# A change to a kernel

A Trainium2 kernel in raw Bass. Each change is traced through the code before it is run; then its result is given, and at the end why.

## The inputs

From the reference program:

~~~python
kernel_name = 'mk_seq_preln_d1_jaxref_r8_6cd500'
~~~

The reference program's inputs, by name, type and shape:

~~~text
L0_attn_x: float32 [4, 512, 256]
L0_attn_Wq: float32 [256, 256]
L0_attn_Wk: float32 [256, 256]
L0_attn_Wv: float32 [256, 256]
L0_attn_Wo: float32 [256, 256]
L0_attn_lq1: float32 [8]
L0_attn_lk1: float32 [8]
L0_attn_lq2: float32 [8]
L0_attn_lk2: float32 [8]
L0_ffn_router_weight: float32 [16, 256]
L0_ffn_e_bias: float32 [16]
L0_ffn_w_up: float32 [16, 256, 128]
L0_ffn_w_down: float32 [16, 128, 256]
L0_ffn_shared_up: float32 [256, 512]
L0_ffn_shared_down: float32 [512, 256]
~~~

## The kernel

This version passes the check below. Parts that the changes do not touch are left out, as marked.

~~~python
import math
from contextlib import ExitStack
from collections import namedtuple
import concourse.bass as bass
from concourse import mybir
F32 = mybir.dt.float32
F32R = mybir.dt.float32r
BF16 = mybir.dt.bfloat16
ALU = mybir.AluOpType
ACT = mybir.ActivationFunctionType
AX = mybir.AxisListType
P = 128
LAMBDA_INIT = 0.8 - 0.6 * math.exp(-0.3 * 12)
EPS = 1e-5
GROUPS = 4
# ... lines 16 to 23 left out
def allocator(nc, stack, where, block=""):
    def tensor(name, shape, dt=F32):
        where[name] = stack.enter_context(nc.sbuf_tensor(block + name, list(shape), dt))
# ... lines 27 to 33 left out
def chained(eng, semaphore, base=0):
    count = [0]
    def link(ins):
        count[0] += 1
        ins.then_inc(semaphore, 1)
        eng.wait_ge(semaphore, base + count[0])
    link.count = count
    return link
def stand(eng, passed):
    eng.sem_inc(passed, 1)
# ... lines 44 to 47 left out
def entries(buf, first, n):
    return buf[:, bass.ds(first, n), :]
def entry(buf, at):
    return entries(buf, at, 1).rearrange("p a s -> p (a s)")
def store_parts(sp, D, K, S, b):
    for m in range(D.KC):
        n = D.G // D.KC
        steps = slice(b * D.G + m * n, b * D.G + (m + 1) * n)
        for dst, at, low in ((S.q, 4 * b + m, 2), (S.k, 4 * b + D.KC + m, 1)):
            sp.dma_start(dst[steps, :, :, low].rearrange("g s r t -> (g s r) t").bitcast(F32),
                         K.part_l[:, at, :].bitcast(F32)).then_inc(K.parts_stored, 16)
            places = slice(0, 2) if low == 2 else slice(0, 3, 2)
            sp.dma_start(dst[steps, :, :, places].rearrange("g s r c t -> (g s r) c t").bitcast(F32),
                         K.part_h[:, at, :].bitcast(F32).unsqueeze(1).to_broadcast([P, 2, D.T])
                         ).then_inc(K.parts_stored, 16)
    sp.dma_start(S.v[b * D.G:(b + 1) * D.G].rearrange("g p w -> p g w"),
# ... lines 64 to 79 left out
def project(nc, D, K, S):
    B, T, E, TB, KC, G, HD, VD, VW = D.B, D.T, D.E, D.TB, D.KC, D.G, D.HD, D.VD, D.VW
    made = {}
    with ExitStack() as st:
# ... lines 84 to 91 left out
        tensor("std", [P, TB])
        tensor("rstd", [P, TB])
# ... lines 94 to 104 left out
        sems("passed lam_loaded eps_set ident_set ones_set masks_set rings_set w_high w_low table_in dve_step var_ready "
             "std_ready xn_ready xT_turned xTh_ready xTl_ready qk_done v_done ph_ready pl_ready "
             "v_copied lam_dot lam_exped")
        M = named(made)
        LN_STEPS = 2 * TB
# ... lines 110 to 132 left out
        def _(act):
# ... lines 134 to 140 left out
            def spread(b):
                act.wait_ge(M.var_ready, b + 1)
                act.activation(M.std[:, :], M.mv[:, :, 1], ACT.Sqrt, bias=K.eps_col[:, 0:1]
                               ).then_inc(M.std_ready, 1)
# ... lines 145 to 154 left out
            def values(b):
                act.wait_ge(M.v_done, b + 3)
                for t in range(TB):
                    act.copy(K.v_stage[:, bass.ds(b, 1), :, t, :, 0:VD].rearrange("p o g h d -> p (o g) h d"),
                             M.ps_v[t // 2][:, (t % 2) * E:(t % 2 + 1) * E].rearrange(
                                 "p (g h d) -> p g h d", g=G, d=VD)).then_inc(M.v_copied, 1)
# ... lines 161 to 180 left out
        def _(pool):
# ... lines 182 to 189 left out
            pool.affine_select(out=K.ident[:, :], in_=K.ident[:, :], pattern=[[-1, P]],
                               compare_op=ALU.is_equal, fill=0.0, base=0,
# ... lines 192 to 205 left out
            pool.affine_select(out=K.mask_b[:, :, :], in_=K.mask_b[:, :, :], pattern=[[0, 4], [1, P]],
                               compare_op=ALU.is_gt, fill=0.0, base=0,
                               channel_multiplier=-1).then_inc(M.masks_set, 1)
            pool.affine_select(out=K.ident_b[:, :], in_=K.ident_b[:, :], pattern=[[-1, P]],
                               compare_op=ALU.is_equal, fill=0.0, base=0,
# ... lines 211 to 215 left out
        def _(dve):
            def x_tile(b, t):
                return entry(M.x, b * TB + t)
            def norm(b):
                for t in range(TB):
                    if isinstance(b, int) and b == 0:
                        dve.wait_ge(x_loaded[t], 16)
                    dve.bn_stats(M.stats[:, t, :], x_tile(b, t)).then_inc(M.dve_step, 1)
                dve.wait_ge(M.dve_step, LN_STEPS * b + TB)
                stand(dve, M.passed)
                for t in range(TB):
                    dve.bn_aggr(M.mv[:, t, :], M.stats[:, t, :]).then_inc(
                        M.var_ready if t == TB - 1 else M.dve_step, 1)
                dve.wait_ge(M.std_ready, b + 1)
                dve.reciprocal(M.rstd[:, :], M.std[:, :]).then_inc(M.dve_step, 1)
                dve.wait_ge(M.dve_step, LN_STEPS * b + 2 * TB)
                dve.wait_ge(M.xT_turned, b + 1)
                for t in range(TB):
                    dve.tensor_scalar(M.xn[:, t, :], x_tile(b, t), M.mv[:, t, 0:1],
                                      M.rstd[:, t:t + 1], ALU.subtract, ALU.mult).then_inc(M.xn_ready, 1)
            def turned_low(b):
                for c in range(KC):
                    dve.wait_ge(M.xTh_ready, KC * b + c + 1)
                    at = KC * (b % 2) + c
                    dve.tensor_tensor(entry(M.xT_l, at), M.ps_t[c][:, :], entry(M.xT_h, at).bitcast(F32),
                                      ALU.subtract).then_inc(M.xTl_ready, 1)
            def parts_low(b):
                for c in range(4):
                    dve.wait_ge(M.ph_ready, 4 * b + c + 1)
                    dve.scalar_tensor_tensor(entry(K.part_l, 4 * b + c), M.ps_qk[c][:, :],
                                             D.SCALE if c < KC else 1.0,
                                             entry(K.part_h, 4 * b + c).bitcast(F32), ALU.mult,
                                             ALU.subtract).then_inc(M.pl_ready, 1)
            norm(0)
            for b in range(1, B):
                dve.wait_ge(x_loaded[TB - 1 + b], 16)
            turned_low(0)
            with dve.Fori(0, B - 1) as b:
                norm(b + 1)
                parts_low(b)
                turned_low(b + 1)
            parts_low(B - 1)
            link = chained(dve, M.dve_step, LN_STEPS * B)
            dve.wait_ge(M.lam_loaded, 64)
            pairs = M.lam_in[:, :, :].rearrange("p (a two) d -> p a two d", two=2)
            link(dve.tensor_tensor(M.lam_pr[:, :, :], pairs[:, :, 0, :], pairs[:, :, 1, :], ALU.mult))
            dve.tensor_reduce(M.lam_sum[:, :], M.lam_pr[:, :, :], AX.X, ALU.add).then_inc(M.lam_dot, 1)
            dve.wait_ge(M.lam_exped, 1)
            link(dve.tensor_tensor(K.neg_lam[:, :], M.lam_exp[:, 1:2], M.lam_exp[:, 0:1], ALU.subtract))
            link(dve.tensor_scalar(K.neg_lam[:, :], K.neg_lam[:, :], -LAMBDA_INIT, None, ALU.add))
        @block.tensor
        def _(pe):
            pe.wait_ge(M.ident_set, 2)
            def turn(b):
                pe.wait_ge(M.xTl_ready, KC * b + KC)
                for t in range(TB):
                    pe.wait_ge(M.xn_ready, TB * b + t + 1)
                    for c in range(KC):
                        ins = pe.transpose(M.ps_t[c][:, t * P:(t + 1) * P],
                                           M.xn[:, t, c * P:(c + 1) * P], K.ident[:, :])
                ins.then_inc(M.xT_turned, 1)
            def queries_keys(b, j):
                pe.wait_ge(M.xTl_ready, KC * b + 2 * KC)
                pe.wait_ge(M.pl_ready, 4 * b + 4)
                for part in range(4):
                    n, m = part // KC, part % KC
                    if m == 0:
                        pe.wait_ge(M.w_low, n + 1)
                    for c in range(KC):
                        ins = matmul3(pe, M.ps_qk[part][:, :],
                                      [w[:, n, c, m * P:(m + 1) * P] for w in (M.w_h, M.w_l)],
                                      [x[:, KC * j + c, :] for x in (M.xT_h, M.xT_l)],
                                      start=c == 0, stop=c == KC - 1)
                    ins.then_inc(M.qk_done, 1)
            def values(b, j):
                pe.wait_ge(M.w_low, 3)
                pe.wait_ge(M.v_copied, 4 * b + 4)
                for t in range(TB):
                    for c in range(KC):
                        ins = matmul3(pe, M.ps_v[t // 2][:, (t % 2) * E:(t % 2 + 1) * E],
                                      [x[:, KC * j + c, t * P:(t + 1) * P] for x in (M.xT_h, M.xT_l)],
                                      [w[:, 2, c, :] for w in (M.w_h, M.w_l)],
                                      start=c == 0, stop=c == KC - 1)
                ins.then_inc(M.v_done, 1)
            def pair(b, last=False):
                for j in range(2):
                    queries_keys(b + j, j)
                    if not (last and j == 1):
                        turn(b + j + 1)
                    values(b + j, j)
            turn(0)
            with pe.Fori(0, B // 2 - 1) as r:
                pair(2 * r)
            pair(B - 2, last=True)
def mix_tensors(D, tensor):
    H = D.G * 2 * D.TB
    tensor("square", [P, H, D.VD])
    tensor("mean_sq", [P, H])
    tensor("head_std", [P, H])
    tensor("head_rstd", [P, H])
    tensor("normed", [P, D.TB, D.E])
    tensor("stats", [P, D.TB, 6])
    tensor("mv", [P, D.TB, 2])
    tensor("std", [P, D.TB])
    tensor("rstd", [P, D.TB])
def heads_T(K, low, c):
# ... lines 322 to 330 stand in the diff
                   scale=1.0 / D.VD).then_inc(K.head_std_ready, 1)
def heads_high(act, D, K, M, b):
    act.wait_ge(K.heads_turned, b + 1)
    for c in range(D.KC):
        act.copy(heads_T(K, 0, c), M.ps_t[c][:, :]).then_inc(K.aTh_ready, 1)
def spread(act, D, K, M, b):
    act.wait_ge(K.var_ready, b + 1)
    act.activation(M.std[:, :], M.mv[:, :, 1], ACT.Sqrt, bias=K.eps_col[:, 0:1]
                   ).then_inc(K.std_ready, 1)
def rows_high(act, D, K, M, b):
    act.wait_ge(K.rows_turned, b + 2)
# ... lines 342 to 394 stand in the diff
def turn_heads(pe, D, K, M, b):
    pe.wait_ge(K.heads_normed, D.TB * b + D.TB)
    pe.wait_ge(K.y_ready, 2 * b + 2)
    turn(pe, D, K, M, K.heads_turned)
def turn_rows(pe, D, K, M, b):
    pe.wait_ge(K.rows_normed, D.TB * b + D.TB)
    turn(pe, D, K, M, K.rows_turned)
def turn(pe, D, K, M, semaphore):
    for c in range(D.KC):
        for t in range(D.TB):
            ins = pe.transpose(M.ps_t[c][:, t * P:(t + 1) * P],
                               M.normed[:, t, c * P:(c + 1) * P], K.ident[:, :])
    ins.then_inc(semaphore, 1)
def project_heads(pe, D, K, M, b):
    pe.wait_ge(K.aTl_ready, D.KC * b + D.KC)
    pe.wait_ge(K.comb_copied, b + 1)
    for t in range(D.TB):
        for c in range(D.KC):
            ins = matmul3(pe, M.ps_x[t // 2][:, (t % 2) * D.E:(t % 2 + 1) * D.E],
                          [heads_T(K, low, c)[:, t * P:(t + 1) * P] for low in range(2)],
                          [w[:, c, :] for w in (K.wo_h, K.wo_l)],
                          start=c == 0, stop=c == D.KC - 1)
    ins.then_inc(K.projected, 1)
def attend(nc, D, K, S):
    T, TB, VD, VW, SH, ROWS, HD, STEPS = D.T, D.TB, D.VD, D.VW, D.SH, D.ROWS, D.HD, D.STEPS
    RING, E, KC, NS, NX = D.RING, D.E, D.KC, D.NS, D.NX
    ROUNDS = STEPS // RING
    made = {}
    with ExitStack() as st:
        tensor, banks, sems = allocator(nc, st, made, "attend_")
        tensor("weights", [P, 2, 2 * E])
        tensor("m_rows", [2 * SH, 2, T], F32R)
        tensor("probs", [P, 5, 2, 512])
        tensor("pv_copy", [P, T])
        tensor("sums_pv", [P, 2, TB, SH, VW])
        tensor("recip", [P, 2, TB, 2, 2])
        tensor("first", [P, TB, 2, VD])
        tensor("second", [P, TB, 2, VD])
        tensor("neg_max", [P, TB, SH])
        tensor("neg_max2", [P, TB, 2, SH], F32R)
        made["ps_s"] = st.enter_context(nc.psum_tensor("ps_s", [P, 2, 2, 512], F32))
        banks("ps_m", 2)
        made["ps_t"] = made["ps_x"] = made["ps_m"]
        banks("ps_pv", 1)
        banks("ps_turn", 1)
        mix_tensors(D, tensor)
        weights_loaded = [st.enter_context(nc.semaphore(f"weights_loaded{j}")) for j in range(2)]
        m_loaded = [st.enter_context(nc.semaphore(f"m_loaded{j}")) for j in range(RING)]
        sems("passed pv_zeroed s_filled exp_done max_filled max_read max_step max_halves m_turned "
             "m_copied weights_high weights_low cut_done pv_stage pv_copied out_turned acc_stored recip_step recip_ready parts_ready mixed")
        M = named(made)
        def chunk(u):
            if u < 2:
                return [(n, 2 * u + n, 0, 0) for n in range(2)]
            if u < 4:
                return [(n, 2 * (u - 2) + n, kb, col) for n in range(2) for kb, col in ((1, 0), (3, 384))]
            return [(s // 2, s, 2, 256 * (s % 2)) for s in range(SH)]
        CHUNKS = 5
        WEIGHT_ROUNDS = NX // RING
        FILLS = [(3, [s]) for s in range(SH)] + [(2, [s]) for s in range(SH)] + [(1, [0, 1]), (1, [2, 3])] \
            + [(0, list(range(SH)))]
        NF = len(FILLS)
        block = st.enter_context(nc.Block())
        @block.sync
        def _(sp):
            def load_weights(n, j):
                sp.wait_ge(M.weights_low, n + 1)
                up, down = M.weights[:, j % 2, 0:E], M.weights[:, j % 2, E:2 * E]
                if isinstance(n, int):
                    sources = S.shared_up[:, n * P:(n + 1) * P], S.shared_down[n * P:(n + 1) * P, :]
                else:
                    e = bass.ds(n - NS, 1)
# ... lines 467 to 507 left out
        def _(pool):
# ... lines 509 to 511 left out
            pool.sem_inc(K.rows_turned, 1)
            def split_low(n, j):
                at = entry(K.ffn_h, n), entry(K.ffn_l, n)
                pool.wait_ge(M.weights_high, n + 1)
                pool.tensor_tensor(at[1], M.weights[:, j % 2, :], at[0].bitcast(F32), ALU.subtract
                                   ).then_inc(M.weights_low, 1)
            def cut(view):
                pool.affine_select(out=view, in_=view, pattern=[[0, SH], [1, P]], compare_op=ALU.is_ge,
                                   fill=0.0, base=0, channel_multiplier=-1).then_inc(M.cut_done, 1)
            def mix(i, j):
# ... lines 522 to 524 left out
                for n, o in enumerate((M.first, M.second)):
                    pool.tensor_tensor(o[:, :, :, :], pv[:, :, :, n, 0:VD],
                                       M.recip[:, j % 2, :, :, n].unsqueeze(3).to_broadcast([P, TB, 2, VD]),
                                       ALU.mult).then_inc(M.parts_ready, 1)
                pool.wait_ge(M.parts_ready, 2 * i + 2)
                pool.tensor_tensor(entry(K.attn, i), M.first[:, :, :, :].rearrange("p t h d -> p (t h d)"),
                                   M.second[:, :, :, :].rearrange("p t h d -> p (t h d)"), ALU.add
                                   ).then_inc(M.mixed, 1)
            def step(i, j, first=False, weights=True):
                pool.wait_ge(M.exp_done, CHUNKS * i + 2 + 2)
                stand(pool, M.passed)
                cut(M.probs[:, 0:2].rearrange("p u n q -> p (u n) q")[:, :, 0:P])
                pool.wait_ge(M.exp_done, CHUNKS * i + 4 + 2)
                stand(pool, M.passed)
# ... lines 539 to 542 left out
                stand(pool, M.passed)
                halves = M.probs[:, 4].rearrange("p n (a q) -> p (n a) q", a=2)
                cut(halves[:, :, 0:P])
# ... lines 546 to 557 left out
            for j in range(RING):
                step(STEPS - RING + j, j, weights=False)
                if j == 0:
                    square(pool, D, K, M, 0)
# ... lines 562 to 616 left out
        def _(dve):
# ... lines 618 to 620 left out
            def reduce(i, j, f, first=False):
                tile, heads = FILLS[f]
# ... lines 623 to 625 left out
                dve.tensor_reduce(M.neg_max[:, tile, heads[0]:heads[-1] + 1],
                                  M.ps_m[(NF * j + f) % 2][:, 0:len(heads) * (tile + 1) * P]
                                  .rearrange("p (s k) -> p s k", s=len(heads)),
                                  AX.X, ALU.max, negate=True).then_inc(M.max_read, 1)
            def halves(i, first=False):
# ... lines 631 to 638 left out
            def store(i, j):
# ... lines 640 to 647 left out
                dve.reciprocal(r.rearrange("p t h two -> p t (h two)"), M.sums_pv[:, j % 2, :, :, VD]
# ... lines 649 to 651 left out
                dve.tensor_scalar(odd, odd, K.neg_lam[:, 0:1], None, ALU.mult).then_inc(M.recip_ready, 1)
            def step(i, j, first=False, last=False):
                ahead = not (last and j >= RING - 2)
                if last and j == 2:
                    head_scale(dve, D, K, M, 0)
                    norm_heads(dve, D, K, M, 0)
# ... lines 658 to 662 left out
                if ahead:
                    halves(i + 2)
                if last and j == 1:
                    mean_square(dve, D, K, M, 0)
                if last and j == 2:
                    heads_low(dve, D, K, M, 0)
                if last and j == 3:
                    add_rows(dve, D, K, M, 0)
                    row_stats(dve, D, K, M, 0)
                    norm_rows(dve, D, K, M, 0)
            for i in range(2):
                for f in range(NF):
                    reduce(i, i, f, first=i == 0)
                halves(i, first=i == 0)
# ... lines 677 to 684 left out
            rows_low(dve, D, K, M, 0)
        @block.tensor
        def _(pe):
# ... lines 688 to 701 left out
            def maxima(i, j, f):
                tile, heads = FILLS[f]
# ... lines 704 to 706 left out
                for n, s in enumerate(heads):
# ... lines 708 to 710 left out
                diagonal = ps[:, 0:len(heads) * n_k].rearrange("p (s k) -> p s k", s=len(heads))
                pe.matmul(diagonal[:, :, n_k - P:n_k], K.ident_b[:, :], K.mask_b[:, 0:len(heads), :],
# ... lines 713 to 802 left out
def experts(nc, D, K, S):
    B, T, E, TB, KC, G, VD, NE, NX, NS = D.B, D.T, D.E, D.TB, D.KC, D.G, D.VD, D.NE, D.NX, D.NS
    GS = NE // GROUPS
    made = {}
    with ExitStack() as st:
# ... lines 808 to 811 left out
        tensor("logitsT", [NE, T])
        tensor("combT", [NE, T])
        tensor("score", [P, TB, NE])
        tensor("biased", [P, TB, NE])
        tensor("pair_sums", [P, TB * GROUPS, 6])
        tensor("group_score", [P, TB, GROUPS])
        tensor("group_mask", [P, TB, GROUPS])
        tensor("top_val", [P, TB])
        tensor("top_key", [P, TB, NE])
        tensor("first_hot", [P, TB, NE])
        tensor("second_hot", [P, TB, NE])
        tensor("order", [P, NE])
        tensor("comb", [P, TB, NE])
# ... lines 825 to 835 left out
        sems("passed order_set rw_turned rw_high rw_low rw_zeroed "
             "logits_done logits_copied logits_turned scored comb_ready comb_turned comb_stored "
             "up_done relu_done weighted act_done high_done low_done down_done out_copied out_turned y_stored")
        M = named(made)
        def later(what, b, n, last):
            if n < NX:
                what(b, n)
            elif not last:
                what(b + 1, n - NX)
        def activate(eng, b, n):
            k = NX * b + n
            if n < NS:
                eng.wait_ge(M.relu_done, k + 1 + 2)
                eng.wait_ge(M.low_done, k + 1)
                left = M.relu[:, n % 2, :]
            else:
                eng.wait_ge(M.weighted, NE * b + n - NS + 1 + 4)
                left = M.act[:, n % 2, :]
            eng.tensor_tensor(M.act[:, n % 2, :], left, M.relu[:, n % 2, :], ALU.mult
                              ).then_inc(M.act_done, 1)
        def low(eng, b, n):
            k = NX * b + n
            eng.wait_ge(M.high_done, k + 1 + 2)
            eng.wait_ge(M.down_done, k + 1)
            eng.tensor_tensor(M.act_l[:, n % 2, :], M.act[:, n % 2, :], M.act_h[:, n % 2, :].bitcast(F32),
                              ALU.subtract).then_inc(M.low_done, 1)
        block = st.enter_context(nc.Block())
        @block.sync
        def _(sp):
            def store_comb(b):
                sp.wait_ge(K.comb_copied, b + 2)
                sp.dma_start(S.comb[:, bass.ds(b * T, T)], M.combT[:, :]).then_inc(M.comb_stored, 16)
                sp.wait_ge(M.comb_stored, 16 * b + 32)
                stand(sp, M.passed)
            def load_weight(b, e):
                sp.wait_ge(M.weighted, NE * b + e + 1)
                sp.dma_start(M.weight[:, e % 4, :],
                             S.comb[e:e + 1, bass.ds(b * T, T)].rearrange("o t -> (o t)").partition_broadcast(P)
                             ).then_inc(weight_loaded[e % 4], 16)
            def store_out(b, pair):
                sp.wait_ge(K.y_ready, 2 * b + pair + 1 + 4)
                sp.dma_start(S.out.rearrange("b (t p) e -> p (b t) e", p=P)[:, bass.ds(b * TB + 2 * pair, 2), :],
                             M.y[:, pair]).then_inc(M.y_stored, 16)
            store_comb(0)
            def batch(b, first=False, last=False):
                for e in range(NE):
                    load_weight(b, e)
                    if e == 4 and not first:
                        store_out(b - 1, 0)
                        store_out(b - 1, 1)
                if not last:
                    store_comb(b + 1)
            batch(0, first=True)
            with sp.Fori(1, B - 1) as b:
                batch(b)
            batch(B - 1, last=True)
            store_out(B - 1, 0)
            store_out(B - 1, 1)
            sp.wait_ge(M.y_stored, 16 * 2 * B + 16)
        @block.gpsimd
        def _(pool):
            pool.sem_inc(M.weighted, 4)
            pool.sem_inc(M.y_stored, 16)
            pool.sem_inc(M.comb_turned, 1)
            pool.sem_inc(M.comb_stored, 16)
            pool.sem_inc(M.relu_done, 2)
            pool.sem_inc(M.out_copied, KC)
            def weigh(b, n):
                e = n - NS
                k = NX * b + n
                pool.wait_ge(M.relu_done, k + 1 + 2)
                pool.wait_ge(weight_loaded[e % 4], 16 * ((NE // 4) * b + e // 4 + 1))
                pool.wait_ge(M.low_done, k + 1)
                pool.tensor_tensor(M.act[:, n % 2, :], M.relu[:, n % 2, :], M.weight[:, e % 4, :],
                                   ALU.mult).then_inc(M.weighted, 1)
            pool.memset(M.rw_h[:, :, :].bitcast(F32), 0.0).then_inc(M.rw_zeroed, 1)
# ... lines 912 to 933 stand in the diff
            with pool.Fori(1, B - 1) as b:
                batch(b)
            batch(B - 1, last=True)
        @block.scalar
        def _(act):
            act.sem_inc(M.low_done, 2)
            act.sem_inc(M.down_done, 2)
            act.sem_inc(M.act_done, 2)
            act.sem_inc(M.out_turned, 2)
            def copy_logits(b):
                act.wait_ge(M.logits_done, b + 1)
                act.copy(M.logitsT[:, :], M.ps_x[0][0:NE, :]).then_inc(M.logits_copied, 1)
            def score(b):
                act.wait_ge(M.logits_turned, b + 1)
                act.activation(M.score[:, :, :].rearrange("p t e -> p (t e)"),
                               M.ps_x[1][:, 0:TB * NE], ACT.Sigmoid).then_inc(M.scored, 1)
            def copy_comb(b):
                act.wait_ge(M.comb_turned, b + 2)
                act.wait_ge(M.comb_stored, 16 * b + 16)
                act.copy(M.combT[:, :], M.ps_x[0][0:NE, :]).then_inc(K.comb_copied, 1)
            def relu(b, n):
                k = NX * b + n
                act.wait_ge(M.up_done, k + 1)
                act.wait_ge(M.act_done, k + 1)
                act.activation(M.relu[:, n % 2, :], M.ps_h[n % 2][:, :], ACT.Relu).then_inc(M.relu_done, 1)
            def high(b, n):
                k = NX * b + n
                act.wait_ge(M.act_done, k + 1 + 2)
                act.wait_ge(M.down_done, k + 1)
                act.copy(M.act_h[:, n % 2, :], M.act[:, n % 2, :]).then_inc(M.high_done, 1)
            def copy_out(b):
                act.wait_ge(M.down_done, NX * b + NX + 2)
                act.wait_ge(M.out_turned, 2 * b + 2)
                for c in range(KC):
                    act.copy(M.outT[:, c, :], M.ps_o[c][:, :]).then_inc(M.out_copied, 1)
            relu(0, 0)
            act.wait_ge(M.rw_turned, 1)
            act.wait_ge(M.rw_zeroed, 2)
            act.copy(M.rw_h[:, :, 0:NE], M.ps_x[0][:, 0:KC * NE].rearrange("p (c e) -> p c e", c=KC)
                     ).then_inc(M.rw_high, 1)
            relu(0, 1)
            high(0, 0)
            copy_logits(0)
            score(0)
            def batch(b, first=False, last=False):
                for n in range(NX):
                    later(relu, b, n + 2, last)
                    later(high, b, n + 1, last)
                    if first and n == 2:
                        copy_comb(0)
                        head_spread(act, D, K, M, 1)
                    if not last:
                        if n == 1 and not first:
                            head_spread(act, D, K, M, b + 1)
                        if n == 4:
                            heads_high(act, D, K, M, b + 1)
                        if n == 8:
                            spread(act, D, K, M, b + 1)
                        if n == 10:
                            rows_high(act, D, K, M, b + 1)
                        if n == 11:
                            copy_logits(b + 1)
                        if n == 12:
                            score(b + 1)
                        if n == 19:
                            copy_comb(b + 1)
                copy_out(b)
            batch(0, first=True)
            with act.Fori(1, B - 1) as b:
                batch(b)
            batch(B - 1, last=True)
        @block.vector
        def _(dve):
# ... lines 1007 to 1057 stand in the diff
                                      ).then_inc(M.comb_ready, 1)
            def add_out(b, pair):
                dve.wait_ge(M.out_turned, 2 * b + pair + 1 + 2)
                dve.wait_ge(M.y_stored, 32 * b + 16)
                rows = entries(K.x_sb, b * TB + 2 * pair, 2)
                dve.tensor_tensor(M.y[:, pair].rearrange("p t e -> p (t e)"),
                                  rows.rearrange("p t e -> p (t e)"), M.ps_t[pair][:, :], ALU.add
                                  ).then_inc(K.y_ready, 1)
            dve.sem_inc(M.high_done, 2)
            dve.wait_ge(M.rw_high, 1)
            dve.tensor_tensor(M.rw_l[:, :, 0:NE], M.ps_x[0][:, 0:KC * NE].rearrange("p (c e) -> p c e", c=KC),
# ... lines 1069 to 1103 stand in the diff
            batch(B - 1, last=True)
            add_out(B - 1, 0)
            add_out(B - 1, 1)
        @block.tensor
        def _(pe):
            def logits(b):
                pe.wait_ge(K.xTl_ready, KC * b + KC)
                pe.wait_ge(K.var_ready, b + 1)
                for c in range(KC):
                    ins = matmul3(pe, M.ps_x[0][:, :], [w[:, c, :] for w in (M.rw_h, M.rw_l)],
                                  [rows_T(K, b, low, c) for low in range(2)],
                                  start=c == 0, stop=c == KC - 1)
                ins.then_inc(M.logits_done, 1)
            def turn_logits(b):
                pe.wait_ge(M.logits_copied, b + 1)
                stand(pe, M.passed)
                for t in range(TB):
                    ins = pe.transpose(M.ps_x[1][:, t * NE:(t + 1) * NE],
                                       M.logitsT[:, t * P:(t + 1) * P], K.ident[0:NE, 0:NE])
                ins.then_inc(M.logits_turned, 1)
            def turn_comb(b):
                pe.wait_ge(M.comb_ready, b + 1)
                for t in range(TB):
                    ins = pe.transpose(M.ps_x[0][0:NE, t * P:(t + 1) * P], M.comb[:, t, :], K.ident[:, :])
                ins.then_inc(M.comb_turned, 1)
            def up(b, n):
                pe.wait_ge(M.relu_done, NX * b + n + 1)
                for c in range(KC):
                    ins = matmul3(pe, M.ps_h[n % 2][:, :], [w[:, n, c * P:(c + 1) * P] for w in (K.ffn_h, K.ffn_l)],
                                  [rows_T(K, b, low, c) for low in range(2)],
                                  start=c == 0, stop=c == KC - 1)
                ins.then_inc(M.up_done, 1)
            def down(b, n):
                if n == 0:
                    pe.wait_ge(M.out_copied, KC * b + KC)
                pe.wait_ge(M.low_done, NX * b + n + 1 + 2)
                for c in range(KC):
                    ins = matmul3(pe, M.ps_o[c][:, :],
                                  [w[:, n, E + c * P:E + (c + 1) * P] for w in (K.ffn_h, K.ffn_l)],
                                  [a[:, n % 2, :] for a in (M.act_h, M.act_l)],
                                  start=n == 0, stop=n == NX - 1)
                ins.then_inc(M.down_done, 1)
            def turn_out(b, pair):
                pe.wait_ge(M.out_copied, KC * b + 2 * KC)
                for t in range(2):
                    for c in range(KC):
                        ins = pe.transpose(M.ps_t[pair][:, t * E + c * P:t * E + (c + 1) * P],
                                           M.outT[:, c, (2 * pair + t) * P:(2 * pair + t + 1) * P],
                                           K.ident[:, :])
                ins.then_inc(M.out_turned, 1)
            up(0, 0)
            pe.wait_ge(K.router_loaded, 32)
            for c in range(KC):
                ins = pe.transpose(M.ps_x[0][:, c * NE:(c + 1) * NE], K.rw_raw[:, c * P:(c + 1) * P],
                                   K.ident[0:NE, 0:NE])
            ins.then_inc(M.rw_turned, 1)
            up(0, 1)
            pe.wait_ge(M.rw_low, 1)
            logits(0)
            turn_logits(0)
            def batch(b, first=False, last=False):
                for n in range(NX):
                    later(up, b, n + 2, last)
                    if not first and n < 2:
                        turn_out(b - 1, n)
                    if first and n == 3:
                        turn_comb(0)
                    if not last:
                        if n == 4:
                            turn_heads(pe, D, K, M, b + 1)
                        if n == 6:
                            project_heads(pe, D, K, M, b + 1)
# ... lines 1176 to 1190 left out
def layer_kernel(nc, x, wq, wk, wv, wo, lq1, lk1, lq2, lk2, router_w, e_bias, w_up, w_down,
                 shared_up, shared_down, out):
    D, S = Shapes(), Tensors()
    kept = {}
    D.B, D.T, D.E = x.shape
    D.HD = lq1.shape[0]
    D.VD = 2 * D.HD
    D.VW = D.VD + 1
    D.KC = D.E // P
    D.TB = D.T // P
    D.SH = 4
    D.ROWS = D.SH * D.HD
    D.G = D.E // D.ROWS
    D.STEPS = D.B * D.G
    D.NE = router_w.shape[0]
    D.NS = shared_up.shape[1] // P
    D.NX = D.NS + D.NE
    D.SCALE = D.HD ** -0.5
    assert D.KC == 2 and D.TB == 4 and D.ROWS == 32 and w_up.shape[2] == P and D.STEPS % 4 == 0 and D.NS == 4 and D.B == 4
# ... lines 1210 to 1212 left out
    D.MIX_STEPS = 4 + 2 * D.TB + 35
    D.RING = 4
# ... lines 1215 to 1217 left out
    S.comb = nc.dram_tensor("comb_rows", [D.NE, D.B * D.T], F32, kind="Internal").ap()
    with ExitStack() as ctx:
        tensor, _, _ = allocator(nc, ctx, kept)
        tensor("attn", [P, D.STEPS, D.TB * 2 * D.VD])
# ... lines 1222 to 1224 left out
        tensor("ffn_h", [P, D.NX, 2 * D.E], F32R)
        tensor("ffn_l", [P, D.NX, 2 * D.E], F32R)
        tensor("eps_col", [P, 1])
        tensor("neg_lam", [P, 1])
        with ExitStack() as attention:
# ... lines 1230 to 1237 left out
            tensor("v_stage", [P, D.B, D.G, D.TB, 2, D.VW])
            kept["x_sb"] = kept["v_stage"][:].rearrange("p b g t h w -> p (b g t h w)")[
                :, 0:D.B * D.TB * D.E].rearrange("p (n e) -> p n e", e=D.E)
            for name in ("x_loaded squared mean_ready head_std_ready dve_step heads_normed heads_turned "
                         "aTh_ready aTl_ready projected var_ready std_ready rows_normed rows_turned "
                         "xTh_ready xTl_ready y_ready comb_copied router_loaded").split():
                kept[name] = attention.enter_context(nc.semaphore("mix_" + name))
            tensor("rw_raw", [D.NE, D.E])
            tensor("bias", [P, D.NE])
# ... lines 1247 to 1256 left out
def kernel(**inputs):
# ... lines 1258 to 1263 left out
    for name in _INS:
        a = _np.ascontiguousarray(inputs[name])
        arrays[f"in_{name}_dram"] = a
        args.append(nc.dram_tensor(f"in_{name}_dram", a.shape, _mybir.dt.from_np(a.dtype), kind="ExternalInput").ap())
    shape = inputs['L0_attn_x'].shape
    out = nc.dram_tensor("out_0_dram", shape, _mybir.dt.float32, kind="ExternalOutput").ap()
# ... lines 1270 to 1272 left out
~~~

## The check

Each version is built for the chip and then run in the instruction-level simulator with its race detector on. The run must end, and the outputs must be finite and agree with the reference within bounds. A version can fail by a data race, a semaphore race, a deadlock, NaN or inf, wrong values, a read of memory that it has not written, or a refusal by the build. The simulator fills memory that was never written with NaN and refuses most reads of bytes that still belong to an earlier tile. The race detector takes semaphore waits and drains, with what follows from them, as order. Queue order serves between TensorE's matmuls and transposes, except in the row-tile case below; on another engine it does not order a compute instruction's write after an earlier compute instruction's read, whatever the distance. It also counts as data races, when nothing orders them, two engines on one PSUM bank and 32-partition quadrant, reads included; two matmuls from different row tiles of one tiling mode into one bank and quadrant; and two Pool instructions in which different Q7 cores both read or both write the same 16 partitions, the cores being counted from each operand's start partition. A wait on an engine's compute instruction covers its earlier compute instructions. Most reads of SBUF or PSUM bytes last written under another tensor's name are refused, padding included.

## Change 1, to the kernel above

~~~diff
--- before.py
+++ after.py
@@ -322,9 +322,14 @@
     return K.q_ring[:, 0, 2 * low + c, :]
 def rows_T(K, b, low, c):
     return K.q_ring[:, bass.ds(1 + b % 2, 1), 2 * low + c, :].rearrange("p o t -> p (o t)")
-def square(pool, D, K, M, b):
-    heads = entries(K.attn, b * D.G, D.G).rearrange("p g (x d) -> p (g x) d", d=D.VD)
-    pool.tensor_tensor(M.square[:, :, :], heads, heads, ALU.mult).then_inc(K.squared, 1)
+def tiles_of(D, halves):
+    return [t for h in halves for t in range(h * D.TB // 2, (h + 1) * D.TB // 2)]
+def square(pool, D, K, M, b, halves=(0, 1)):
+    n = D.G // 2
+    for h in halves:
+        heads = entries(K.attn, b * D.G + h * n, n).rearrange("p g (x d) -> p (g x) d", d=D.VD)
+        x = M.square.shape[1] // 2
+        pool.tensor_tensor(M.square[:, h * x:(h + 1) * x, :], heads, heads, ALU.mult).then_inc(K.squared, 1)
 def head_spread(act, D, K, M, b):
     act.wait_ge(K.mean_ready, b + 1)
     act.activation(M.head_std[:, :], M.mean_sq[:, :], ACT.Sqrt, bias=K.eps_col[:, 0:1],
@@ -342,53 +347,58 @@
     for c in range(D.KC):
         act.copy(rows_T(K, b, 0, c), M.ps_t[c][:, :]).then_inc(K.xTh_ready, 1)
 def mean_square(dve, D, K, M, b):
-    dve.wait_ge(K.squared, b + 1)
+    dve.wait_ge(K.squared, 2 * b + 2)
     dve.tensor_reduce(M.mean_sq[:, :], M.square[:, :, :], AX.X, ALU.add).then_inc(K.mean_ready, 1)
 def head_scale(dve, D, K, M, b):
     link = chained(dve, K.dve_step, D.MIX_STEPS * b)
     dve.wait_ge(K.head_std_ready, b + 1)
     link(dve.reciprocal(M.head_rstd[:, :], M.head_std[:, :]))
     link(dve.tensor_scalar(M.head_rstd[:, :], M.head_rstd[:, :], 1.0 - LAMBDA_INIT, None, ALU.mult))
-def norm_heads(dve, D, K, M, b):
-    dve.wait_ge(K.rows_turned, b + 1)
+def norm_heads(dve, D, K, M, b, halves=(0, 1)):
+    if 0 in halves:
+        dve.wait_ge(K.rows_turned, b + 1)
     heads = entries(K.attn, b * D.G, D.G).rearrange("p g (t h d) -> p g t h d", t=D.TB, d=D.VD)
     scale = M.head_rstd[:, :].rearrange("p (g t h) -> p g t h", t=D.TB, h=2)
-    for t in range(D.TB):
+    for t in tiles_of(D, halves):
         dve.tensor_tensor(M.normed[:, t, :].rearrange("p (g h d) -> p g h d", g=D.G, d=D.VD),
                           heads[:, :, t], scale[:, :, t].unsqueeze(3).to_broadcast([P, D.G, 2, D.VD]),
                           ALU.mult).then_inc(K.heads_normed, 1)
-def heads_low(dve, D, K, M, b):
-    for c in range(D.KC):
+def heads_low(dve, D, K, M, b, halves=(0, 1)):
+    for c in halves:
         dve.wait_ge(K.aTh_ready, D.KC * b + c + 1)
         dve.tensor_tensor(heads_T(K, 1, c), M.ps_t[c][:, :], heads_T(K, 0, c).bitcast(F32),
                           ALU.subtract).then_inc(K.aTl_ready, 1)
-def add_rows(dve, D, K, M, b):
+def add_rows(dve, D, K, M, b, halves=(0, 1)):
     dve.wait_ge(K.x_loaded, 16 * b + 16)
     dve.wait_ge(K.projected, b + 1)
-    for pair in range(2):
+    for pair in halves:
         rows = entries(K.x_sb, b * D.TB + 2 * pair, 2).rearrange("p t e -> p (t e)")
         dve.tensor_tensor(rows, rows, M.ps_x[pair][:, :], ALU.add).then_inc(K.dve_step, 1)
-def row_stats(dve, D, K, M, b):
+def row_stats(dve, D, K, M, b, halves=(0, 1)):
     base = D.MIX_STEPS * b + 2
-    dve.wait_ge(K.dve_step, base + 2)
-    stand(dve, M.passed)
-    for t in range(D.TB):
+    if 0 in halves:
+        dve.wait_ge(K.dve_step, base + 2)
+        stand(dve, M.passed)
+    for t in tiles_of(D, halves):
         dve.bn_stats(M.stats[:, t, :], entry(K.x_sb, b * D.TB + t)).then_inc(K.dve_step, 1)
+    if 1 not in halves:
+        return
     dve.wait_ge(K.dve_step, base + 2 + D.TB)
     stand(dve, M.passed)
     for t in range(D.TB):
         dve.bn_aggr(M.mv[:, t, :], M.stats[:, t, :]).then_inc(
             K.var_ready if t == D.TB - 1 else K.dve_step, 1)
-def norm_rows(dve, D, K, M, b):
-    dve.wait_ge(K.std_ready, b + 1)
-    dve.reciprocal(M.rstd[:, :], M.std[:, :]).then_inc(K.dve_step, 1)
-    dve.wait_ge(K.dve_step, D.MIX_STEPS * b + 4 + 2 * D.TB)
-    dve.wait_ge(K.heads_turned, b + 1)
-    for t in range(D.TB):
+def norm_rows(dve, D, K, M, b, halves=(0, 1)):
+    if 0 in halves:
+        dve.wait_ge(K.std_ready, b + 1)
+        dve.reciprocal(M.rstd[:, :], M.std[:, :]).then_inc(K.dve_step, 1)
+        dve.wait_ge(K.dve_step, D.MIX_STEPS * b + 4 + 2 * D.TB)
+        dve.wait_ge(K.heads_turned, b + 1)
+    for t in tiles_of(D, halves):
         dve.tensor_scalar(M.normed[:, t, :], entry(K.x_sb, b * D.TB + t), M.mv[:, t, 0:1],
                           M.rstd[:, t:t + 1], ALU.subtract, ALU.mult).then_inc(K.rows_normed, 1)
-def rows_low(dve, D, K, M, b):
-    for c in range(D.KC):
+def rows_low(dve, D, K, M, b, halves=(0, 1)):
+    for c in halves:
         dve.wait_ge(K.xTh_ready, D.KC * b + c + 1)
         dve.tensor_tensor(rows_T(K, b, 1, c), M.ps_t[c][:, :], rows_T(K, b, 0, c).bitcast(F32),
                           ALU.subtract).then_inc(K.xTl_ready, 1)
@@ -912,22 +922,25 @@
             pool.memset(M.rw_l[:, :, :].bitcast(F32), 0.0).then_inc(M.rw_zeroed, 1)
             for e in range(NE):
                 pool.memset(M.order[:, e:e + 1], float(NE - e)).then_inc(M.order_set, 1)
-            def next_square(b):
+            def next_square(b, half):
                 pool.wait_ge(K.mean_ready, b + 1)
-                square(pool, D, K, M, b + 1)
+                square(pool, D, K, M, b + 1, halves=(half,))
             def shared(b):
                 activate(pool, b, 0)
                 for n in range(NS):
                     if n + 1 < NS:
                         activate(pool, b, n + 1)
                     low(pool, b, n)
-                    if n == 1:
-                        next_square(b)
+                    if n < 2:
+                        next_square(b, n)
             def batch(b, first=False, last=False):
                 if first:
                     shared(b)
-                elif not last:
-                    next_square(b)
+                else:
+                    for n in range(NS):
+                        if n < 2 and not last:
+                            next_square(b, n)
+                        activate(pool, b, n)
                 for n in range(NS, NX):
                     weigh(b, n)
             batch(0, first=True)
@@ -1007,51 +1020,62 @@
             STEPS = D.MIX_STEPS
             def over(x, n):
                 return x[:, :].unsqueeze(2).to_broadcast([P, TB, n])
-            def top(link, vals, n, hot):
+            def top_keys(link, vals, n):
                 key = M.top_key[:, :, 0:n]
                 link(dve.tensor_reduce(M.top_val[:, :], vals, AX.X, ALU.max))
                 link(dve.tensor_tensor(key, vals, over(M.top_val, n), ALU.is_equal))
                 link(dve.tensor_tensor(key, key, M.order[:, 0:n].unsqueeze(1).to_broadcast([P, TB, n]), ALU.mult))
+            def top_hot(link, n, hot):
+                key = M.top_key[:, :, 0:n]
                 link(dve.tensor_reduce(M.top_val[:, :], key, AX.X, ALU.max))
                 link(dve.tensor_tensor(hot, key, over(M.top_val, n), ALU.is_equal))
             def top_one(link, vals, n, hot):
-                top(link, vals, n, hot)
+                top_hot(link, n, hot)
                 link(dve.scalar_tensor_tensor(vals, hot, FAR, vals, ALU.mult, ALU.add))
-            def top_other(link, vals, n, hot, both):
-                top(link, vals, n, hot)
+            def top_other(link, n, hot, both):
+                top_hot(link, n, hot)
                 link(dve.tensor_tensor(both, both, hot, ALU.add))
             def route(b, part):
-                done = [0, 6, 12, 19, 25, 31][part]
+                done = [0, 3, 6, 9, 12, 15, 19, 22, 25, 28, 31, 34][part]
                 link = chained(dve, K.dve_step, STEPS * b + 4 + 2 * TB + done)
                 groups = [hot[:, :, 0:GROUPS] for hot in (M.first_hot, M.second_hot)]
                 chosen, other = M.first_hot[:, :, :], M.second_hot[:, :, :]
+                s = M.biased[:, :, :].rearrange("p t (g k) -> p (t g) k", g=GROUPS)
+                def pair_sum(at, d):
+                    link(dve.tensor_tensor(M.pair_sums[:, :, at:at + GS - d], s[:, :, 0:GS - d],
+                                           s[:, :, d:GS], ALU.add))
                 if part == 0:
                     dve.wait_ge(M.scored, b + 1)
                     link(dve.tensor_tensor(M.biased[:, :, :], M.score[:, :, :],
                                            K.bias[:, :].unsqueeze(1).to_broadcast([P, TB, NE]), ALU.add))
-                    s = M.biased[:, :, :].rearrange("p t (g k) -> p (t g) k", g=GROUPS)
-                    for at, d in ((0, 1), (3, 2), (5, 3)):
-                        link(dve.tensor_tensor(M.pair_sums[:, :, at:at + GS - d], s[:, :, 0:GS - d],
-                                               s[:, :, d:GS], ALU.add))
+                    pair_sum(0, 1)
+                    pair_sum(3, 2)
+                elif part == 1:
+                    pair_sum(5, 3)
                     link(dve.tensor_reduce(M.group_score[:, :, :].rearrange("p t g -> p (t g)"),
                                            M.pair_sums[:, :, :], AX.X, ALU.max))
                     link(dve.tensor_copy(M.group_mask[:, :, :], M.group_score[:, :, :]))
-                elif part == 1:
+                elif part in (2, 4):
+                    top_keys(link, M.group_mask[:, :, :], GROUPS)
+                elif part == 3:
                     top_one(link, M.group_mask[:, :, :], GROUPS, groups[0])
-                elif part == 2:
-                    top_other(link, M.group_mask[:, :, :], GROUPS, groups[1], groups[0])
+                elif part == 5:
+                    top_other(link, GROUPS, groups[1], groups[0])
                     link(dve.tensor_tensor(
                         M.biased[:, :, :].rearrange("p t (g k) -> p t g k", g=GROUPS),
                         M.biased[:, :, :].rearrange("p t (g k) -> p t g k", g=GROUPS),
                         groups[0].unsqueeze(3).to_broadcast([P, TB, GROUPS, GS]), ALU.mult))
-                elif part == 3:
+                elif part in (6, 8):
+                    top_keys(link, M.biased[:, :, :], NE)
+                elif part == 7:
                     top_one(link, M.biased[:, :, :], NE, chosen)
-                elif part == 4:
-                    top_other(link, M.biased[:, :, :], NE, other, chosen)
-                else:
+                elif part == 9:
+                    top_other(link, NE, other, chosen)
+                elif part == 10:
                     link(dve.tensor_tensor(chosen, chosen, M.score[:, :, :], ALU.mult))
                     link(dve.tensor_reduce(M.top_val[:, :], chosen, AX.X, ALU.add))
                     link(dve.tensor_scalar(M.top_val[:, :], M.top_val[:, :], 1e-20, None, ALU.add))
+                else:
                     link(dve.reciprocal(M.top_val[:, :], M.top_val[:, :]))
                     dve.wait_ge(M.comb_turned, b + 1)
                     dve.tensor_tensor(M.comb[:, :, :], chosen, over(M.top_val, NE), ALU.mult
@@ -1069,35 +1093,30 @@
                               M.rw_h[:, :, 0:NE].bitcast(F32), ALU.subtract).then_inc(M.rw_low, 1)
             dve.wait_ge(M.order_set, NE)
             dve.wait_ge(K.router_loaded, 32)
-            for part in range(6):
+            for part in range(12):
                 route(0, part)
             def batch(b, first=False, last=False):
+                def next_mix(n, half):
+                    stages = {3: norm_heads, 4: heads_low, 6: add_rows, 7: row_stats, 9: norm_rows, 10: rows_low}
+                    if n == 0 and half == 0:
+                        mean_square(dve, D, K, M, b + 1)
+                    if n == 2 and half == 0:
+                        head_scale(dve, D, K, M, b + 1)
+                    if n in stages:
+                        stages[n](dve, D, K, M, b + 1, halves=(half,))
+                    if 13 <= n < 19:
+                        route(b + 1, 2 * (n - 13) + half)
                 for n in range(NX):
                     if not (first and n + 1 < NS):
                         later(lambda b, n: low(dve, b, n), b, n + 1, last)
-                    if not (first and n + 2 < NS):
-                        later(lambda b, n: activate(dve, b, n), b, n + 2, last)
+                    if not last:
+                        next_mix(n, 0)
+                    if NS <= n + 2 < NX:
+                        activate(dve, b, n + 2)
                     if n in (1, 2) and not first:
                         add_out(b - 1, n - 1)
                     if not last:
-                        if n == 0:
-                            mean_square(dve, D, K, M, b + 1)
-                        if n == 2:
-                            head_scale(dve, D, K, M, b + 1)
-                        if n == 3:
-                            norm_heads(dve, D, K, M, b + 1)
-                        if n == 4:
-                            heads_low(dve, D, K, M, b + 1)
-                        if n == 6:
-                            add_rows(dve, D, K, M, b + 1)
-                        if n == 7:
-                            row_stats(dve, D, K, M, b + 1)
-                        if n == 9:
-                            norm_rows(dve, D, K, M, b + 1)
-                        if n == 10:
-                            rows_low(dve, D, K, M, b + 1)
-                        if 13 <= n < 19:
-                            route(b + 1, n - 13)
+                        next_mix(n, 1)
             batch(0, first=True)
             with dve.Fori(1, B - 1) as b:
                 batch(b)
~~~

### Trace

1. Hunks in order.
- `square` is split in halves over `M.square` and `K.squared`.
- `mean_square` waits for `2 * b + 2`.
- `norm_heads`, `heads_low`, `add_rows`, `row_stats`, `norm_rows` and `rows_low` take `halves`. They touch `M.normed`, `K.q_ring`, `K.x_sb`, `M.ps_t`, `M.ps_x`, `K.dve_step` and the ready semaphores.
- Pool `next_square(b, half)`. Outside the first batch, Pool now also runs `activate(pool, b, n)` for n = 0..3, writing `M.act` and incrementing `M.act_done`.
- `route` goes from 6 to 12 parts on `K.dve_step`.
- Vector `batch` uses `next_mix` twice per n, and `activate(dve, b, n + 2)` runs only for `NS <= n + 2 < NX`.

2. Sizes. `pair_sums` has 6 columns, so GS = 4, NE = 16 and NX = 20. The preset is 2 on each of `low_done`, `down_done`, `act_done`, `relu_done` and `high_done`.

3. Squares. Does the doubled count fit every caller? The attention part calls `square(pool, D, K, M, 0)` with both halves, giving `squared` = 2, and `mean_square(.., 0)` waits for 2. Batch 0 adds two, and `mean_square(.., 1)` waits for 4. The overwrite waits `K.mean_ready >= b + 1`, so the earlier reduce has finished. H/2 columns per half cover the G/2 steps, since H = G·2·TB. Counts and ranges agree.

4. `dve_step` in the mix. `head_scale` links 2, `add_rows` adds 2 over its halves, and `row_stats` half 0 waits for base + 2, that is +4. Four `bn_stats` bring +8, and half 1 waits for base + 2 + 4 = +8. Three counted `bn_aggr` and the reciprocal reach +12, equal to the wait `4 + 2 * D.TB`. In `norm_rows` half 1 needs no new wait, because half 0 on the same queue has already waited for `rstd`. `norm_heads` half 1 likewise follows half 0's `rows_turned` wait.

5. Route. Operations per part are 3, 3, 3, 3, 3, 4, 3, 3, 3, 3, 3, 1. Running sums are 0, 3, 6, 9, 12, 15, 19, 22, 25, 28, 31, 34, matching `done`, and the end is 35 as in `MIX_STEPS`. Does an interleaved op touch `top_key` or `top_val` between parts? Only `activate`, `low` and `add_out` sit there, and they touch neither. They do not increment `dve_step`, so each `link` wait still meets its own producer.

6. Could the longer Pool queue deadlock? In batch b Pool runs square half 0, activate(b,0), square half 1, activate(b,1). activate(b,0) needs low(b-1,18), which Vector issues at n = 17 with no need of the next batch. activate(b,1) needs low(b-1,19), issued at n = 18. Vector's low(b,0) at n = 19 needs high(b,0), which needs Pool's activate(b,0), already reachable. `mean_square(b+1)` in batch b at n = 0 needs both square halves; they wait only for `mean_ready >= b + 1`, raised one batch earlier (batch 0's by the attention part). In batch 0 Pool's `shared` does its own lows. No cycle appears.

7. The increments of `act_done` now come from two engines in alternation. Pool to Vector first: activate(b,3) is on Pool, activate(b,4) on Vector. The latter waits `M.weighted, NE * b + n - NS + 1 + 4`, whose increment comes from Pool's weigh(b,4), later in Pool's queue than activate(b,3). A wait on an engine's compute instruction covers its earlier compute instructions, so that direction is ordered.

8. Vector to Pool: activate(b-1,19) on Vector, then activate(b,0) on Pool. Take b = 1, so k = 19 and k = 20. Before either, `act_done` is 2 + 19 = 21. Pool's activate(1,0) waits:
- `eng.wait_ge(M.relu_done, k + 1 + 2)`: 23, so relu 20 is done.
- `eng.wait_ge(M.low_done, k + 1)`: 21, so low 18 is done.

Neither names activation 19. Can they imply it?

9. relu 20 waits `act_done >= 21`, met once activation 18 is done, and `up_done >= 21`. up 20 waits `relu_done >= 21`, that is relu 18. Scalar's queue is, at n = 17, relu 19 and high 18, then at n = 18, relu 20 and high 19. So relu 20 comes before high 19, the first Scalar instruction that needs activation 19. PE's place for `down` in the loop is left out, but down n needs only low n for n > 0, and down 19 needs high 19; `up(20)` is issued first in iteration n = 18, before anything that iteration could demand of 19.

10. low 18 is on Vector at n = 17: `low(dve, b, n)` for 18, then `next_mix(17, 0)`, which is `route(1, 8)` with three chained ops, and only then `activate(dve, b, 19)`. So low 18 precedes activation 19, and its completion says nothing about 19.

11. Does Pool's own queue close it? Before activate(1,0) stand weigh(0,19) and `next_square(1, 0)`. weigh(0,19) waits for relu 19, its weight load and `low_done >= 20`, that is low 17. The square waits for `mean_ready >= 2`, raised at n = 0 of batch 0. No wait there touches `act_done` or a result of activation 19. weigh 19 is its predecessor, not its successor.

12. Consequence. With 21 on `act_done`, Pool's increment for k = 20 and Vector's for k = 19 are unordered. high(0,19) waits `M.act_done, k + 1 + 2` = 22, and either increment meets it. If Pool's comes first, Scalar copies `M.act[:, 1, :]` while Vector may still be multiplying into it. The other wait of high 19, `down_done >= 20`, concerns down 17 only. Before the change, Vector ran both activations, 19 and then next-batch 0, in one queue, so its increments came in order; that order went with the removed `later(... activate ...)`.

13. Remaining places. activate(b,1) on Pool needs relu 21, which is behind high 19 on Scalar, so it is no second instance by itself. In the Vector loop n+2 = 4..19 covers exactly the weighted units, so none is missed or doubled. The same hole recurs at batches 1 to 2 and 2 to 3; before batch 3 Pool has no square in front of the activation. `M.act[:, 0]` itself is safe: low 18 is awaited.

14. Weighing. Counts, ranges and progress hold. The fault is the `act_done` wait of high(b-1,19), which increments from two unordered engines can meet. Timing may well give the right numbers, since Pool's square delays it, but the order is not established by any wait. The dependent read of `M.act[:, 1]` is the data-race face of the same hole; the ambiguous wait comes first. The forecast is a semaphore race on `act_done`.

Verdict before the run: it fails with a semaphore race (chance of passing: 6 in 100).

### Result

The version failed with a semaphore race.

~~~text
SemaphoreRace: Activation (I-5225) waits for semaphore $210 experts_act_done >= 22, which can be met by Pool (I-4854) (incremented it to 22) and also by DVE (I-5844) (incremented it to 23): on hardware the wait may pass after either.
~~~

## Trying a fix

Steps 8 to 12 found it: semaphore $210 `experts_act_done` >= 22 is high 19 on Activation, met by Pool I-4854 (activation 20, to 22) or DVE I-5844 (activation 19, to 23). Pool needs a wait for activation 19 before `activate(pool, b, 0)`.

~~~diff
--- before.py
+++ after.py
@@ -941,4 +941,6 @@
                         if n < 2 and not last:
                             next_square(b, n)
+                        if n == 0:
+                            pool.wait_ge(M.act_done, NX * b + 2)
                         activate(pool, b, n)
                 for n in range(NS, NX):
~~~

The preset 2 plus all `NX * b` earlier activations make the awaited count, 22 at b = 1, so Pool's increment comes after Vector's and 22 again means activation 19. The later way back to Vector goes through `M.weighted`. The new wait could deadlock, but activation 19 needs only weigh 19, earlier on Pool, and Vector work of the previous batch. A second hidden fault in the split stages remains the larger risk. Chance of passing: 88 in 100.

The patched version passed the check.

The run confirms that the wait orders Pool's increment after Vector's and that no deadlock results; the patched version was not run on a chip. It cures the fault, and the order that it adds is that everything on Pool from `activate(pool, b, 0)` on comes after activation 19 of the batch before. The forecast's "activation 19 needs only weigh 19" and Vector work is too narrow: low 18, ahead of it on Vector, waits for `high_done` and `down_done`, so Scalar and TensorE must progress too.

## Why change 1 failed

The deciding rule is the check's: an increment that a wait does not count, but that could meet it in place of one that it counts, must be ordered after that wait or after the increments that the wait counts. Pool's increment for activation 20 is ordered after neither the wait of high 19 nor Vector's increment for activation 19. In the passing kernel both activations stood in Vector's queue through the removed `later(lambda b, n: activate(dve, b, n), b, n + 2, last)`. A chip can be harmed too: the Trainium skill's architecture page says engines run in parallel and are ordered only by semaphores, so high 19 could copy `M.act[:, 1]` before Vector's multiply is complete.

The trace in hindsight. The forecast was right, by the real cause, and steps 8 to 12 decided it. Step 5 has one slip that changes nothing: `add_out` runs at n = 1 and 2, so it does not sit between the route parts of n = 13 to 18. Step 6 says that both square halves wait only for `mean_ready`, but half 1 also stands behind `activate(pool, b, 0)` on Pool and so behind that activation's waits; no cycle comes of it. Step 13 gives too weak a reason for activate(b,1): high 19 has the ambiguous wait itself, and relu 21 waits for the same `act_done >= 22`, so neither orders anything after activation 19. What does is `low_done >= k + 1`, which means low 19, later than activation 19 on Vector. Step 9 set the left-out place of `down` aside, resting on the printed wait for low n; step 14's remark that Pool's square may delay the increment is a guess about timing. The result settles the doubt over whether another wait orders the two increments. That the patched version passes also supports steps 3 to 6 on counts and progress.

To carry over. When some instructions of a chain that increments one counting semaphore move to another engine, check each handover in both directions, including the one across the batch boundary: the first increment on the new engine must be ordered, by a wait of its own or by others that imply it, after the last on the old one, or else after every wait that it could meet too early.
